# Gated Toeplitz token mixing, then slot experts with attention dispatch and combine

A Trainium2 kernel in raw Bass, and a series of changes to it. Each change is traced through the code, then its result is given.

The kernel handles 16 tiles in three phases: `step` (gated mixing through DFT matmuls, residual and layer norm), `dispatch` (softmax attention into 16 slots) and `combine` (attention back to the tokens and a second norm), with the expert layer between the last two. Each engine runs its own stream, and `steps` unrolls the first and last values of t around a `Fori` loop that treats two tiles per trip. A step works on several tiles at once: offsets such as `has(-1)` and `has(-2)` serve older tiles while `has(1)` prepares the next. Many buffers have two slots chosen by parity, while `res_sb`, `cres`, `mv_sb` and `rstd_sb` have one and the eight PSUM banks are shared between uses. Semaphores, most with counts that grow with t, order the engines against each other, and dependent DVE ops as well.

## The inputs

The reference program's inputs, by name, type and shape:

~~~text
L0_attn_x: float32 [16, 256, 128]
L0_attn_u_w: float32 [128, 384]
L0_attn_u_b: float32 [384]
L0_attn_v_w: float32 [128, 384]
L0_attn_v_b: float32 [384]
L0_attn_o_w: float32 [384, 128]
L0_attn_o_b: float32 [128]
L0_attn_pos_w: float32 [1, 64]
L0_attn_pos_b: float32 [64]
L0_attn_lw0: float32 [64, 64]
L0_attn_lb0: float32 [64]
L0_attn_lw1: float32 [64, 64]
L0_attn_lb1: float32 [64]
L0_attn_lw2: float32 [64, 64]
L0_attn_lb2: float32 [64]
L0_attn_out_w: float32 [64, 384]
L0_attn_out_b: float32 [384]
L0_ffn_slot_query: float32 [1, 16, 128]
L0_ffn_d_Wq: float32 [128, 128]
L0_ffn_d_Wk: float32 [128, 128]
L0_ffn_d_Wv: float32 [128, 128]
L0_ffn_d_Wo: float32 [128, 128]
L0_ffn_d_bq: float32 [128]
L0_ffn_d_bk: float32 [128]
L0_ffn_d_bv: float32 [128]
L0_ffn_d_bo: float32 [128]
L0_ffn_c_Wq: float32 [128, 128]
L0_ffn_c_Wk: float32 [128, 128]
L0_ffn_c_Wv: float32 [128, 128]
L0_ffn_c_Wo: float32 [128, 128]
L0_ffn_c_bq: float32 [128]
L0_ffn_c_bk: float32 [128]
L0_ffn_c_bv: float32 [128]
L0_ffn_c_bo: float32 [128]
L0_ffn_e_ln_g: float32 [16, 128]
L0_ffn_e_ln_b: float32 [16, 128]
L0_ffn_e_W1: float32 [16, 128, 512]
L0_ffn_e_b1: float32 [16, 512]
L0_ffn_e_Wg: float32 [16, 128, 512]
L0_ffn_e_bg: float32 [16, 512]
L0_ffn_e_W2: float32 [16, 512, 128]
L0_ffn_e_b2: float32 [16, 128]
~~~

## The kernel

This version passes the check below. Parts that the changes do not touch are left out, as marked.

~~~python
from contextlib import ExitStack
import numpy as np
import concourse.bass as bass
from concourse import mybir
F32 = mybir.dt.float32
BF16 = mybir.dt.bfloat16
ALU = mybir.AluOpType
ACT = mybir.ActivationFunctionType
AX = mybir.AxisListType
P = 128
B = 16
N = 256
D = 128
CH = 384
NC = CH // P
R = 64
NF = 256
NQ = NF // P
H = 16
DH = D // H
S = 16
HS = H * S
FF = 512
NFC = FF // P
LN_EPS = 1e-5
RMS_EPS = 1e-8
SCALE = float(1.0 / np.sqrt(DH))
SHARED = 10752
PAIRS = B // 2
W_MAIN = {"u_w": CH, "o_w": NC * D, "u_b": NC}
W_SLOT = {"d_Wq": D, "d_WkT": D, "d_Wv": D, "d_Wo": D, "c_Wq": D, "c_Wk": D, "c_Wv": D, "c_Wo": D,
          "slotT": S, "d_bq": 1, "d_bk": 1, "d_bv": 1, "d_bo": 1, "c_bq": 1, "c_bk": 1, "c_bv": 1,
          "ln_gT": S, "ln_bT": S, "b1T": S * NFC, "bgT": S * NFC, "b2T": S}
W_CONST = {"ident": P, "mean": P, "headmask": HS, "diagmask": 2 * D, "pick": S}
W_POS = {"pos_w": R, "pos_b": R, "index": 2, "decay": 2, "part": 3}
ROW_V, ROW_O, ROW_C = 0, CH, CH + D
ROWS = CH + 2 * D
def columns(widths):
    at, out = 0, {}
    for name, width in widths.items():
        out[name] = slice(at, at + width)
        at += width
    return out, at
def later(j, p, k):
    return j + (p + k) // 2, (p + k) % 2
def build(nc, xT, x, v_w, w_main, w_slot, w_const, w_pos, w_lin, rows, dft_t, dft_f, dft_i, experts, out):
# ... lines 47 to 51 left out
    with ctx:
        def sb(name, shape, dt=F32):
            return ctx.enter_context(nc.sbuf_tensor(name, shape, dt))
        def sem(name):
            return ctx.enter_context(nc.semaphore(name))
        shared = sb("shared", [P, SHARED])
        top = [0]
        def phase():
            top[0] = 0
        def part_of(shape):
            n = int(np.prod(shape))
            v = shared[:, top[0]:top[0] + n]
            top[0] += n
            assert top[0] <= SHARED
            if len(shape) == 1:
                return v
            names = "abcd"[:len(shape)]
            return v.rearrange(f"p ({' '.join(names)}) -> p {' '.join(names)}",
                               **dict(zip(names[1:], shape[1:])))
# ... lines 71 to 79 left out
        def main(name):
            return main_sb[:, main_at[name]]
        def slot(name):
            return slot_sb[:, slot_at[name]]
        def const(name):
            return const_sb[:, const_at[name]]
        def pos(name):
            return pos_sb[:, pos_at[name]]
# ... lines 88 to 137 left out
        x1_out = nc.dram_tensor("x1_scratch", (B, P, N), F32, kind="Internal").ap()
        v2_out = nc.dram_tensor("v2_scratch", (B, P, N), F32, kind="Internal").ap()
# ... lines 140 to 186 left out
        bank = [ctx.enter_context(nc.psum_tensor(f"bank{i}", [P, 512], F32)) for i in range(8)]
# ... lines 188 to 202 left out
        s_pms, s_prms, s_half = sem("s_pms"), sem("s_prms"), sem("s_half")
        s_seen = sem("s_seen")
        s_ve, c_ve, e_ve, e_rstd = sem("s_ve"), sem("c_ve"), sem("e_ve"), sem("e_rstd")
        s_dq, s_dqb, s_dA, s_prep, s_pchain2 = sem("s_dq"), sem("s_dqb"), sem("s_dA"), sem("s_prep"), sem("s_pchain2")
        s_vps, s_v, s_sd = sem("s_vps"), sem("s_v"), sem("s_sd")
        s_fwd, s_prod, s_Y = sem("s_fwd"), sem("s_prod"), sem("s_Y")
        s_ups, s_u, s_inv, s_odd, s_y, s_g = (sem("s_ups"), sem("s_u"), sem("s_inv"), sem("s_odd"), sem("s_y"),
                                              sem("s_g"))
        s_ops, s_res, s_bn, s_mv, s_rstd, s_x1 = (sem("s_ops"), sem("s_res"), sem("s_bn"), sem("s_mv"),
                                                  sem("s_rstd"), sem("s_x1"))
        s_xtps, s_x1T, s_v2ps, s_v2 = sem("s_xtps"), sem("s_x1T"), sem("s_v2ps"), sem("s_v2")
        d_sps, d_max, d_mc, d_nb, d_p, d_tps, d_pT = (sem("d_sps"), sem("d_max"), sem("d_mc"), sem("d_nb"),
                                                      sem("d_p"), sem("d_tps"), sem("d_pT"))
# ... lines 216 to 218 left out
        c_sps, c_max, c_sub, c_exp, c_sum, c_rec, c_p = (sem("c_sps"), sem("c_max"), sem("c_sub"), sem("c_exp"),
                                                         sem("c_sum"), sem("c_rec"), sem("c_p"))
        c_tps, c_pT, c_ops, c_res, c_bn, c_mv, c_rstd, c_y = (sem("c_tps"), sem("c_pT"), sem("c_ops"), sem("c_res"),
                                                              sem("c_bn"), sem("c_mv"), sem("c_rstd"), sem("c_y"))
        def wait(eng, semaphore, n):
            if isinstance(n, int) and n <= 0:
                return
            eng.wait_ge(semaphore, n)
        def steps(eng, step, before, after, first, last):
            def one(t):
                step(t // 2, t % 2, lambda k: 0 <= t + k < B)
            lo = (before + 1) // 2
            hi = (B - after) // 2
            for t in range(first, 2 * lo):
                one(t)
            with eng.Fori(lo, hi) as j:
                step(j, 0, lambda k: True)
                step(j, 1, lambda k: True)
            for t in range(2 * hi, last):
                one(t)
        block = ctx.enter_context(nc.Block())
        @block.sync
        def _(sp):
# ... lines 242 to 252 left out
            sp.dma_start(slot_sb[:, :], w_slot).then_inc(l_slot, 16)
            def step(j, p, has):
                t = 2 * j + p
                ja, pa = later(j, p, -2)
                jb, pb = later(j, p, -1)
                if has(0):
                    wait(sp, l_exp[p], 16 * j)
                    sp.dma_start(exp_sb[:, bass.ds(t, 1), :].rearrange("p a f -> p (a f)"),
                                 experts[bass.ds(t, 1), :, :].rearrange("a p f -> p (a f)")).then_inc(l_exp[p], 16)
                if has(0):
                    wait(sp, s_res, t - 1)
                    sp.dma_start(x_sb[:, p, :], x[bass.ds(t, 1), :, :].rearrange("a p n -> p (a n)")
                                 ).then_inc(l_x[p], 16)
                if has(-2):
                    sp.wait_ge(s_v2, t - 1)
                    sp.dma_start(v2_out[bass.ds(2 * ja + pa, 1), :, :].rearrange("a p n -> p (a n)"),
                                 v2_sb[:, pa, :, :].rearrange("p h d -> p (h d)")).then_inc(st_v2[pa], 16)
                if has(2):
                    sp.wait_ge(s_ups, t + 1)
                    sp.dma_start(xT_sb[:, p, :], xT[bass.ds(t + 2, 1), :, :].rearrange("a p n -> p (a n)")
                                 ).then_inc(l_xT[p], 16)
                if has(-1):
                    sp.wait_ge(s_x1, t)
                    sp.dma_start(x1_out[bass.ds(2 * jb + pb, 1), :, :].rearrange("a p n -> p (a n)"),
                                 x1_sb[:, pb, :, :].rearrange("p h d -> p (h d)")).then_inc(st_x1[pb], 16)
                    sp.wait_ge(s_x1T, t)
                    sp.dma_start(x1T_all[:, bass.ds(2 * jb + pb, 1), :].rearrange("p a n -> p (a n)"),
                                 x1T_sb[:, pb, :]).then_inc(st_x1T[pb], 16)
            steps(sp, step, 2, 2, 0, B + 2)
            for p in range(2):
                sp.wait_ge(st_v2[p], 16 * PAIRS)
                sp.wait_ge(st_x1[p], 16 * PAIRS)
            def values(j, p, has):
                t = 2 * j + p
                wait(sp, d_zps, t - 1)
                sp.dma_start(v2_in[:, p, :], v2_out[bass.ds(t, 1), :, :].rearrange("a p n -> p (a n)")
                             ).then_inc(l_v2[p], 16)
            steps(sp, values, 2, 0, 0, B)
            def residuals(j, p, has):
                t = 2 * j + p
                if has(0):
                    wait(sp, c_res, t - 1)
                    sp.dma_start(x1_in[:, p, :], x1_out[bass.ds(t, 1), :, :].rearrange("a p n -> p (a n)")
                                 ).then_inc(l_x1[p], 16)
                if has(-2):
                    ja, pa = later(j, p, -2)
                    sp.wait_ge(c_y, t - 1)
                    sp.dma_start(out[bass.ds(2 * ja + pa, 1), :, :].rearrange("a p n -> p (a n)"),
                                 y_out[:, pa, :, :].rearrange("p h d -> p (h d)")).then_inc(st_out[pa], 16)
            steps(sp, residuals, 2, 0, 0, B + 2)
            for p in range(2):
                sp.wait_ge(st_out[p], 16 * PAIRS)
        @block.tensor
        def _(pe):
            mm = nc.tensor.matmul
            def project_v(j, p):
                for h in range(2):
                    mm(bank[h][:, 0:CH], xT_sb[:, p, h * P:(h + 1) * P], vw_sb[:, :], start=True, stop=False)
                    mm(bank[h][:, 0:CH], ones_bf[:, :], row_parts[:, ROW_V:ROW_V + CH],
                       start=False, stop=True).then_inc(s_vps, 1)
            pe.wait_ge(l_const, 16)
            pe.wait_ge(l_lin, 16)
            for layer in range(4):
# ... lines 316 to 335 left out
                pe.wait_ge(s_pactT, layer + 1)
                w = lin_sb[:, layer * R:(layer + 1) * R] if layer < 3 else lin_sb[:, 3 * R:3 * R + CH]
                for c in range(2):
                    o = bank[5 + c][:, 0:R] if layer < 3 else bank[5 + c][:, 0:CH]
                    mm(o, pactT[:, c, :], w, start=True, stop=True).then_inc(s_plin, 1)
            pe.wait_ge(s_coef, 2)
# ... lines 342 to 349 left out
            def step(j, p, has):
                t = 2 * j + p
                if has(0):
                    pe.wait_ge(s_sd, t + 1)
                    if isinstance(t, int) and t == 0:
                        pe.wait_ge(s_A, 4)
                        pe.wait_ge(l_f, 16)
                    else:
                        pe.wait_ge(s_prod, 4 * t)
                    for q in range(NQ):
# ... lines 360 to 372 left out
                if has(1):
                    jn, pn = later(j, p, 1)
                    pe.wait_ge(l_xT[pn], 16 * (jn + 1))
                    pe.wait_ge(s_v, 2 * t + 2)
                    wait(pe, s_res, t - 1)
                    wait(pe, s_v2, t - 1)
                    project_v(jn, pn)
                if has(0):
# ... lines 381 to 383 left out
                    for c in range(NC):
                        o = bank[2 + c // 2][:, (c % 2) * N:(c % 2 + 1) * N]
                        mm(o, main("u_w")[:, c * P:(c + 1) * P], xT_sb[:, p, :], start=True,
                           stop=True).then_inc(s_ups, 1) if c == NC - 1 else \
                            mm(o, main("u_w")[:, c * P:(c + 1) * P], xT_sb[:, p, :], start=True, stop=True)
                if has(-1):
                    pe.wait_ge(s_g, t)
                    if has(1):
                        pe.wait_ge(s_v, 2 * t + 4)
                    wait(pe, s_res, t - 1)
                    for h in range(2):
                        o = bank[0][:, h * D:(h + 1) * D]
                        for c in range(NC):
                            mm(o, g_sb[:, c, h, :], main("o_w")[:, c * D:(c + 1) * D], start=(c == 0), stop=False)
                        final = mm(o, ones_bf[:, :], row_parts[:, ROW_O:ROW_O + D], start=False, stop=True)
                    final.then_inc(s_ops, 1)
# ... lines 400 to 411 left out
                            final = mm(bank[3][:, c * P:(c + 1) * P], Y_i[:, q, c * P:(c + 1) * P],
                                       dft_i_sb[:, q, 1, :], start=(q == 0), stop=(q == NQ - 1))
                    final.then_inc(s_inv, 1)
                if has(-1):
                    _, pb = later(j, p, -1)
                    pe.wait_ge(s_x1, t)
                    wait(pe, s_v2, t - 1)
                    for h in range(2):
                        final = nc.tensor.transpose(bank[1][:, h * P:(h + 1) * P], x1_sb[:, pb, h, :], ident)
                    final.then_inc(s_xtps, 1)
            steps(pe, step, 2, 2, 0, B + 2)
            def scores(j, p):
                t = 2 * j + p
                wait(pe, d_p, 2 * (t - 1))
                for c in range(2):
                    final = mm(bank[p][:, c * N:(c + 1) * N], dA[:, c * P:(c + 1) * P],
                               x1T_all[:, bass.ds(t, 1), :].rearrange("p a n -> p (a n)"), start=True, stop=True)
                final.then_inc(d_sps, 1)
            for p in range(2):
                pe.wait_ge(st_x1T[p], 16 * PAIRS)
            pe.wait_ge(s_res, B)
            pe.wait_ge(s_v2, B)
            scores(0, 0)
            def dispatch(j, p, has):
                t = 2 * j + p
                if has(1):
                    scores(*later(j, p, 1))
                if has(0):
                    pe.wait_ge(d_p, 2 * t + 2)
                    wait(pe, d_pT, t - 1)
                    for h in range(2):
                        for c in range(2):
                            final = nc.tensor.transpose(bank[2 + p][:, h * HS + c * P:h * HS + (c + 1) * P],
                                                        dP[:, p, c, h * P:(h + 1) * P], ident)
                    final.then_inc(d_tps, 1)
                if has(-1):
                    jb, pb = later(j, p, -1)
                    pe.wait_ge(d_pT, t)
                    pe.wait_ge(l_v2[pb], 16 * (jb + 1))
                    wait(pe, d_z, 2 * (t - 2))
                    for c in range(2):
                        for h in range(2):
                            final = mm(bank[4 + pb][:, c * D:(c + 1) * D], dPT[:, pb, h, c * P:(c + 1) * P],
                                       v2_in[:, pb, h * D:(h + 1) * D],
                                       start=(h == 0), stop=(h == 1))
                    final.then_inc(d_zps, 1)
                if has(-2):
                    _, pa = later(j, p, -2)
                    pe.wait_ge(d_z, 2 * (t - 1))
                    wait(pe, d_o, t - 3)
                    for c in range(2):
                        final = mm(bank[6 + pa][:, 0:S], dZ[:, pa, c, :], const("pick"), start=(c == 0), stop=(c == 1))
                    final.then_inc(d_ops, 1)
            steps(pe, dispatch, 3, 2, 0, B + 2)
            flat = "p s b -> p (s b)"
            pe.wait_ge(d_o, B)
            mm(bank[0][:, 0:S * B], slot("d_Wo"), dOT[:, :, :].rearrange("p b s -> p s b"), start=True,
               stop=True).then_inc(e_pe, 1)
            pe.wait_ge(e_chain, 2)
            mm(bank[1][:, 0:S * B], const("mean"), eo[:, :, :].rearrange(flat), start=True, stop=True).then_inc(e_pe, 1)
# ... lines 472 to 496 left out
            def queries(j, p):
                t = 2 * j + p
                wait(pe, c_q, t)
                mm(bank[0][:, 0:N], slot("c_Wq"), x1T_all[:, bass.ds(t, 1), :].rearrange("p a n -> p (a n)"),
                   start=True, stop=True).then_inc(c_qps, 1)
            queries(0, 0)
            def combine(j, p, has):
                t = 2 * j + p
                if has(0):
# ... lines 506 to 534 left out
                    for h in range(2):
                        o = bank[6 + pa][:, h * D:(h + 1) * D]
                        for c in range(2):
                            mm(o, cPT[:, pa, c, h * P:(h + 1) * P], vo[:, pa, c, :], start=(c == 0), stop=False)
                        final = mm(o, ones_bf[:, :], row_parts[:, ROW_C:ROW_C + D], start=False, stop=True)
                    final.then_inc(c_ops, 1)
            steps(pe, combine, 3, 2, 0, B + 2)
        @block.scalar
        def _(act):
            def silu_v():
                pass
            def v_of(j, p):
                t = 2 * j + p
                for h in range(2):
                    act.wait_ge(s_vps, 2 * t + h + 1)
                    if h == 0:
                        wait(act, s_sd, t)
                    nc.scalar.activation(v_sb[:, h, :], bank[h][:, 0:CH], ACT.Silu).then_inc(s_v, 1)
            v_of(0, 0)
            def step(j, p, has):
                t = 2 * j + p
                if has(-2):
                    ja, pa = later(j, p, -2)
                    act.wait_ge(s_v2ps, t - 1)
                    wait(act, st_v2[pa], 16 * ja)
                    nc.scalar.activation(v2_sb[:, pa, :, :].rearrange("p h d -> p (h d)"), bank[1][:, 256:512],
                                         ACT.Copy).then_inc(s_v2, 1)
                if has(1):
                    v_of(*later(j, p, 1))
                if has(0):
                    act.wait_ge(s_ups, t + 1)
                    wait(act, s_g, t - 1)
                    for c in range(NC):
                        final = nc.scalar.activation(u_sb[:, p, c, :],
                                                     bank[2 + c // 2][:, (c % 2) * N:(c % 2 + 1) * N],
                                                     ACT.Silu, bias=main("u_b")[:, c:c + 1])
                    final.then_inc(s_u, 1)
                    act.wait_ge(s_inv, t + 1)
                    wait(act, s_y, 2 * t)
                    nc.scalar.activation(odd_sb[:, :, :].rearrange("p c n -> p (c n)"), bank[3][:, 0:CH],
                                         ACT.Copy).then_inc(s_odd, 1)
                if has(-1):
                    jb, pb = later(j, p, -1)
                    act.wait_ge(s_xtps, t)
                    wait(act, st_x1T[pb], 16 * jb)
                    nc.scalar.activation(x1T_sb[:, pb, :], bank[1][:, 0:N], ACT.Copy).then_inc(s_x1T, 1)
            steps(act, step, 2, 2, 0, B + 2)
            def dispatch(j, p, has):
                t = 2 * j + p
                if has(0):
                    act.wait_ge(d_nb, t + 1)
                    wait(act, d_tps, t - 1)
                    wait(act, d_rec, t - 1)
                    for c in range(2):
                        nc.scalar.activation(dP[:, p, c, :], bank[p][:, c * N:(c + 1) * N], ACT.Exp,
                                             bias=dnb[:, p, c:c + 1], scale=SCALE,
                                             accum_out=dsum[:, p, c:c + 1]).then_inc(d_p, 1)
                    act.wait_ge(d_tps, t + 1)
                    wait(act, d_zps, t - 1)
                    nc.scalar.activation(dPT[:, p, :, :].rearrange("p h s -> p (h s)"), bank[2 + p][:, :],
                                         ACT.Copy).then_inc(d_pT, 1)
            steps(act, dispatch, 3, 0, 0, B)
            for half in range(2):
                es = slice(half * 8, half * 8 + 8)
                for k, buf in ((0, eu_in), (1, eg_in)):
                    act.wait_ge(e_in, 2 * half + k + 1)
                    v = buf[:, es, :, :].rearrange("p e f b -> p (e f b)")
                    nc.scalar.activation(v, v, ACT.Silu).then_inc(e_act, 1)
            def q_out(j, p):
                t = 2 * j + p
                act.wait_ge(c_qps, t + 1)
                wait(act, c_sps, t - 1)
                nc.scalar.activation(cqT[:, p, :], bank[0][:, 0:N], ACT.Identity, bias=slot("c_bq")).then_inc(c_q, 1)
            q_out(0, 0)
            def combine(j, p, has):
                t = 2 * j + p
                if has(0):
                    act.wait_ge(c_vops, t + 1)
                    wait(act, c_ops, t - 1)
                    nc.scalar.activation(vo[:, p, :, :].rearrange("p c d -> p (c d)"), bank[1][:, 0:2 * D],
                                         ACT.Copy).then_inc(c_vo, 1)
                if has(1):
                    q_out(*later(j, p, 1))
                if has(0):
                    act.wait_ge(c_sub, t + 1)
                    wait(act, c_p, t - 1)
                    nc.scalar.activation(ce[:, p, :, :].rearrange("p h s -> p (h s)"),
                                         cs[:, p, :, :].rearrange("p h s -> p (h s)"), ACT.Exp,
                                         scale=SCALE).then_inc(c_exp, 1)
                if has(-1):
                    _, pb = later(j, p, -1)
                    act.wait_ge(c_tps, t)
                    wait(act, c_ops, t - 2)
                    nc.scalar.activation(cPT[:, pb, :, :].rearrange("p c n -> p (c n)"), bank[4 + pb][:, :],
                                         ACT.Copy).then_inc(c_pT, 1)
            steps(act, combine, 3, 2, 0, B + 1)
        @block.gpsimd
        def _(pool):
            tt = nc.gpsimd.tensor_tensor
            nc.gpsimd.memset(ones_bf[:, :], 1.0).then_inc(s_ones, 1)
            nc.gpsimd.memset(plus_half[:, :], 0.5).then_inc(s_half, 1)
            nc.gpsimd.memset(minus_half[:, :], -0.5).then_inc(s_half, 1)
            pool.wait_ge(s_half, 2)
            for layer in range(4):
                pool.wait_ge(s_pms, layer + 1)
                tt(prms[:, 1, :], prms[:, 0, :], plus_half[:, :], ALU.pow).then_inc(s_prms, 1)
            def sums(j, p):
                t = 2 * j + p
                pool.wait_ge(s_v, 2 * t + 2)
                wait(pool, s_fwd, t - 1)
                tt(vs_sb[:, p, :], v_sb[:, 0, :], v_sb[:, 1, :], ALU.add)
                tt(vd_sb[:, p, :], v_sb[:, 0, :], v_sb[:, 1, :], ALU.subtract).then_inc(s_sd, 1)
            sums(0, 0)
            def step(j, p, has):
                t = 2 * j + p
                if has(-1):
                    _, pb = later(j, p, -1)
                    pool.wait_ge(s_y, 2 * t)
                    pool.wait_ge(s_u, t)
                    wait(pool, s_ops, t - 1)
                    tt(g_sb[:, :, :, :].rearrange("p c h n -> p c (h n)"),
                       y_sb[:, :, :, :].rearrange("p c h n -> p c (h n)"), u_sb[:, pb, :, :],
                       ALU.mult).then_inc(s_g, 1)
                if has(0):
                    wait(pool, s_inv, t)
                    pool.wait_ge(s_prod, 4 * t + 2)
                    tt(Y_r[:, :, :], rr[:, :, :], ii[:, :, :], ALU.subtract).then_inc(s_Y, 1)
                    pool.wait_ge(s_prod, 4 * t + 4)
                    tt(Y_i[:, :, :], ri[:, :, :], ir[:, :, :], ALU.add).then_inc(s_Y, 1)
                if has(-1):
                    pool.wait_ge(s_ve, t)
                    tt(rstd_sb[:, :], ve_sb[:, :], minus_half[:, 0:2], ALU.pow).then_inc(s_rstd, 1)
                if has(1):
                    sums(*later(j, p, 1))
            steps(pool, step, 2, 2, 0, B + 1)
            pool.wait_ge(e_ve, 1)
            tt(erstd.rearrange("p s b -> p (s b)"), eh2.rearrange("p s b -> p (s b)"), minus_half[:, :],
               ALU.pow).then_inc(e_rstd, 1)
            mask = const("headmask").rearrange("p (h s) -> p h s", h=H)
            pool.wait_ge(e_chain, 11)
            def blocks(j, p):
                t = 2 * j + p
                wait(pool, c_sps, t - 1)
                tt(kb[:, p, :, :], ckT[:, bass.ds(t, 1), :].to_broadcast([P, H, S]), mask, ALU.mult).then_inc(c_blk, 1)
                wait(pool, c_vops, t - 1)
                tt(vb[:, p, :, :], cvT[:, bass.ds(t, 1), :].to_broadcast([P, H, S]), mask, ALU.mult).then_inc(c_blk, 1)
            blocks(0, 0)
            def combine(j, p, has):
                t = 2 * j + p
                if has(1):
                    blocks(*later(j, p, 1))
                if has(-2):
                    pool.wait_ge(c_ve, t - 1)
                    tt(rstd_sb[:, :], ve_sb[:, :], minus_half[:, 0:2], ALU.pow).then_inc(c_rstd, 1)
                if has(0):
                    pool.wait_ge(c_rec, t + 1)
                    wait(pool, c_tps, t - 1)
                    tt(cp[:, p, :, :].rearrange("p h (g s) -> p (h g) s", s=S), ce[:, p, :, :],
                       crec[:, p, :].unsqueeze(2).to_broadcast([P, 2 * H, S]), ALU.mult).then_inc(c_p, 1)
            steps(pool, combine, 3, 2, 0, B + 2)
        @block.vector
        def _(dve):
            tt = nc.vector.tensor_tensor
            ts = nc.vector.tensor_scalar
            stt = nc.vector.scalar_tensor_tensor
            copy = nc.vector.tensor_copy
# ... lines 701 to 713 left out
            part = pos("part")[0:3, :]
            ts(row_sum, row_hi[:, :], part[:, 0:1], None, ALU.mult).then_inc(s_rowstep, 1)
            dve.wait_ge(s_rowstep, 8)
            stt(row_sum2, row_mid[:, :], part[:, 1:2], row_sum, ALU.mult,
# ... lines 718 to 721 left out
            def link(ins):
                chain[0] += 1
                ins.then_inc(s_pchain, 1)
                dve.wait_ge(s_pchain, chain[0])
# ... lines 726 to 729 left out
            for layer in range(4):
                link(tt(psq[:, :, :], ph[:, :, :], ph[:, :, :], ALU.mult))
                link(nc.vector.tensor_reduce(pss[:, :], psq[:, :, :], AX.X, ALU.add))
                ts(prms[:, 0, :], pss[:, :], 1.0 / R, None, ALU.mult).then_inc(s_pms, 1)
                dve.wait_ge(s_prms, layer + 1)
                link(ts(prms[:, 2, :], prms[:, 1, :], RMS_EPS, None, ALU.add))
                link(nc.vector.reciprocal(pss[:, :], prms[:, 2, :]))
                wait(dve, s_ptr, 2 * layer)
# ... lines 738 to 743 left out
                if layer == 1:
                    dve.wait_ge(s_dq, 1)
                    link(ts(dqT[:, :], bank[4][:, 0:S], slot("d_bq"), None, ALU.add))
                    tt(dq_blocks[:, :, :], dqT[:, :].unsqueeze(1).to_broadcast([P, H, S]),
                       const("headmask").rearrange("p (h s) -> p h s", h=H), ALU.mult).then_inc(s_dqb, 1)
# ... lines 749 to 753 left out
                for c in range(2):
                    if layer < 3:
                        last = copy(ph[:, c, :], bank[5 + c][:, 0:R])
                        if c == 1:
                            link(last)
                    else:
                        ts(coef[:, c, :], bank[5 + c][:, 0:CH], pos("decay")[:, c:c + 1], None,
                           ALU.mult).then_inc(s_coef, 1)
            dve.wait_ge(s_prep, 1)
            ts(dcs[:, :], dc[:, :], SCALE, None, ALU.mult)
            ts(slot_b[:, :], slot("slotT"), slot("d_bo"), None, ALU.add)
            for part in range(2):
                for q in range(NQ):
# ... lines 767 to 769 left out
            def statistics(src, n, s_src, s_stats, s_mean, s_eps):
                dve.wait_ge(s_src, n + 1)
                for h in range(2):
                    last = nc.vector.bn_stats(st_sb[:, h, :], src[:, h, :])
                last.then_inc(s_stats, 1)
                dve.wait_ge(s_stats, n + 1)
                dve.sem_inc(s_seen, 1)
                for h in range(2):
                    last = nc.vector.bn_aggr(mv_sb[:, h, :], st_sb[:, h, :])
                last.then_inc(s_mean, 1)
                dve.wait_ge(s_mean, n + 1)
                ts(ve_sb[:, :], mv_sb[:, :, 1], LN_EPS, None, ALU.add).then_inc(s_eps, 1)
            def normalise(src, dst, n, s_inverse, s_dst):
                dve.wait_ge(s_inverse, n + 1)
                for h in range(2):
                    last = ts(dst[:, h, :], src[:, h, :], mv_sb[:, h, 0:1], rstd_sb[:, h:h + 1], ALU.subtract,
                              ALU.mult)
                last.then_inc(s_dst, 1)
            def step(j, p, has):
                t = 2 * j + p
                if has(0):
                    dve.wait_ge(s_fwd, t + 1)
                    wait(dve, s_Y, 2 * t)
                    for q in range(NQ):
                        last = tt(rr[:, q, :], bank[4 + q][:, 0:CH], A_r[:, q, :], ALU.mult)
                    last.then_inc(s_prod, 1)
                    for q in range(NQ):
                        last = tt(ii[:, q, :], bank[6 + q][:, 0:CH], A_i[:, q, :], ALU.mult)
                    last.then_inc(s_prod, 1)
                    for q in range(NQ):
                        last = tt(ri[:, q, :], bank[6 + q][:, 0:CH], A_r[:, q, :], ALU.mult)
                    last.then_inc(s_prod, 1)
                    for q in range(NQ):
                        last = tt(ir[:, q, :], bank[4 + q][:, 0:CH], A_i[:, q, :], ALU.mult)
                    last.then_inc(s_prod, 1)
                if has(-1):
                    jb, pb = later(j, p, -1)
                    dve.wait_ge(l_x[pb], 16 * (jb + 1))
                    wait(dve, s_x1, t - 1)
                    dve.wait_ge(s_ops, t)
                    tt(res_sb[:, :, :].rearrange("p h d -> p (h d)"), bank[0][:, 0:2 * D],
                       x_sb[:, pb, :], ALU.add).then_inc(s_res, 1)
                    wait(dve, st_x1[pb], 16 * jb)
                    wait(dve, s_xtps, t - 2)
                    statistics(res_sb, t - 1, s_res, s_bn, s_mv, s_ve)
                    normalise(res_sb, x1_sb[:, pb, :, :], t - 1, s_rstd, s_x1)
                if has(0):
                    dve.wait_ge(s_odd, t + 1)
                    wait(dve, s_g, t)
                    even = bank[2][:, 0:CH].rearrange("p (c n) -> p c n", c=NC)
                    tt(y_sb[:, :, 0, :], even, odd_sb[:, :, :], ALU.add).then_inc(s_y, 1)
                    tt(y_sb[:, :, 1, :], even, odd_sb[:, :, :], ALU.subtract).then_inc(s_y, 1)
            steps(dve, step, 2, 2, 0, B + 1)
            def dispatch(j, p, has):
                t = 2 * j + p
                if has(0):
                    dve.wait_ge(d_sps, t + 1)
                    nc.vector.tensor_reduce(dmax[:, p, :], bank[p][:, :].rearrange("p (c n) -> p c n", c=2), AX.X,
                                            ALU.max).then_inc(d_max, 1)
                    dve.wait_ge(d_max, t + 1)
                    tt(dmc[:, p, :], dmax[:, p, :], dc[:, :], ALU.add).then_inc(d_mc, 1)
                    dve.wait_ge(d_mc, t + 1)
                    stt(dnb[:, p, :], dmc[:, p, :], -SCALE, dcs[:, :], ALU.mult, ALU.add).then_inc(d_nb, 1)
                if has(-1):
                    _, pb = later(j, p, -1)
                    dve.wait_ge(d_p, 2 * t)
                    nc.vector.reciprocal(drec[:, pb, :], dsum[:, pb, :]).then_inc(d_rec, 1)
                    dve.wait_ge(d_rec, t)
                    dve.wait_ge(d_zps, t)
                    wait(dve, d_ops, t - 2)
                    for c in range(2):
                        stt(dZ[:, pb, c, :], bank[4 + pb][:, c * D:(c + 1) * D], drec[:, pb, c:c + 1],
                            const("diagmask")[:, c * D:(c + 1) * D], ALU.mult, ALU.mult).then_inc(d_z, 1)
                if has(-2):
                    ja, pa = later(j, p, -2)
                    dve.wait_ge(d_ops, t - 1)
                    ts(dOT[:, bass.ds(2 * ja + pa, 1), :].rearrange("p a s -> p (a s)"), bank[6 + pa][:, 0:S],
                       slot("d_bv"), None, ALU.add).then_inc(d_o, 1)
            steps(dve, dispatch, 2, 2, 0, B + 2)
            def bcast(ap):
                return ap.unsqueeze(2).to_broadcast([P, ap.shape[1], B])
            en = [0]
            def elink(ins):
                en[0] += 1
                ins.then_inc(e_chain, 1)
                dve.wait_ge(e_chain, en[0])
            def grid(ap):
                return ap.rearrange("p (s b) -> p s b", b=B)
# ... lines 858 to 863 left out
            dve.wait_ge(e_pe, 3)
            ts(eh2[:, :, :], grid(bank[1][:, 0:S * B]), LN_EPS, None, ALU.add).then_inc(e_ve, 1)
            dve.wait_ge(e_rstd, 1)
            elink(tt(eh1[:, :, :], ecen[:, :, :], erstd[:, :, :], ALU.mult))
# ... lines 868 to 885 left out
            dve.wait_ge(e_pe, 7)
            elink(ts(ckT[:, :, :].rearrange("p b s -> p (b s)"), bank[0][:, 0:S * B], slot("c_bk"), None, ALU.add))
            elink(ts(cvT[:, :, :].rearrange("p b s -> p (b s)"), bank[0][:, S * B:2 * S * B], slot("c_bv"), None,
                     ALU.add))
            def combine(j, p, has):
# ... lines 891 to 897 left out
                    tt(cs[:, p, :, :], s, cmax[:, p, :].unsqueeze(2).to_broadcast([P, 2 * H, S]),
                       ALU.subtract).then_inc(c_sub, 1)
                if has(-2):
                    ja, pa = later(j, p, -2)
                    dve.wait_ge(c_ops, t - 1)
                    dve.wait_ge(l_x1[pa], 16 * (ja + 1))
                    wait(dve, c_y, t - 2)
                    tt(cres[:, :, :].rearrange("p h d -> p (h d)"), bank[6 + pa][:, 0:2 * D],
                       x1_in[:, pa, :], ALU.add).then_inc(c_res, 1)
                    wait(dve, st_out[pa], 16 * ja)
                    statistics(cres, t - 2, c_res, c_bn, c_mv, c_ve)
                if has(0):
                    dve.wait_ge(c_exp, t + 1)
                    wait(dve, c_p, t - 1)
                    nc.vector.tensor_reduce(csum[:, p, :], ce[:, p, :, :], AX.X, ALU.add).then_inc(c_sum, 1)
                    dve.wait_ge(c_sum, t + 1)
                    nc.vector.reciprocal(crec[:, p, :], csum[:, p, :]).then_inc(c_rec, 1)
                if has(-2):
                    _, pa = later(j, p, -2)
                    normalise(cres, y_out[:, pa, :, :], t - 2, c_rstd, c_y)
            steps(dve, combine, 3, 2, 0, B + 2)
def constants():
    theta = np.pi * (2 * np.arange(NF) + 1) / (2 * NF)
    centre = np.arange(P) - (N - 1) / 2
    t = np.arange(N)
    dft_f = np.stack([np.cos(np.outer(centre, theta)), -np.sin(np.outer(centre, theta))], 1)
    dft_t = np.stack([np.cos(np.outer(t, theta)), -np.sin(np.outer(t, theta))], 1).reshape(2, P, 2, NF)
    dft_i = np.stack([np.cos(np.outer(theta, centre)), -np.sin(np.outer(theta, centre))], 1) / NF
    row = np.arange(P)
    of_head = (row[:, None] // DH == np.arange(H)[None, :])
    headmask = np.repeat(of_head[:, :, None], S, 2).reshape(P, HS)
    diag = np.stack([(c * (P // S) + row[:, None] // S) == (np.arange(D)[None, :] // DH) for c in range(2)], 1)
    pick = (row[:, None] % S) == np.arange(S)[None, :]
    const = np.concatenate([np.eye(P), np.full((P, P), 1.0 / D), headmask, diag.reshape(P, 2 * D), pick], 1)
    decay = np.float32(0.99) ** t.astype(np.float32)
    f = lambda a: np.ascontiguousarray(a, dtype=np.float32)
    return dict(dft_f=f(dft_f), dft_t=f(dft_t.transpose(1, 0, 2, 3)),
                dft_i=f(dft_i.reshape(NQ, P, 2, P).transpose(1, 0, 2, 3)), const=f(const),
                index=f(t.reshape(2, P).T), decay=f(decay.reshape(2, P).T), part=f(row[:, None] == np.arange(3)))
def kernel(**inputs):
    import concourse.bacc as bacc
# ... lines 939 to 944 left out
    arrays = {
# ... lines 946 to 955 left out
        "w_const": c["const"],
        "w_pos": cat(np.broadcast_to(a["attn_pos_w"], (P, R)), np.broadcast_to(a["attn_pos_b"][None], (P, R)),
                     c["index"], c["decay"], c["part"]),
        "w_lin": np.concatenate([cat(a["attn_lw0"], a["attn_lw1"], a["attn_lw2"], a["attn_out_w"]),
                                 cat(a["attn_lb0"][None], a["attn_lb1"][None], a["attn_lb2"][None],
                                     a["attn_out_b"][None])], 0),
        "rows": np.broadcast_to(cat(a["attn_v_b"][None], a["attn_o_b"][None], a["ffn_c_bo"][None]), (3, ROWS)),
# ... lines 963 to 968 left out
    args = [nc.dram_tensor(k, v.shape, F32, kind="ExternalInput").ap() for k, v in arrays.items()]
    args.append(nc.dram_tensor("out", (B, P, N), F32, kind="ExternalOutput").ap())
# ... lines 971 to 975 left out
~~~

## The check

Each version is built for the chip and then run in the instruction-level simulator with its race detector on. The run must end, and the outputs must be finite and agree with the reference within bounds. A version can fail by a data race (a PSUM bank conflict among them), a semaphore race, a deadlock, NaN or inf, wrong values, a read of memory that it has not written, or a refusal by the build. The simulator fills memory that was never written with NaN and refuses most reads of bytes that still belong to an earlier tile.

## Change 1, to the kernel above

~~~diff
--- before.py
+++ after.py
@@ -227,7 +227,7 @@
         def steps(eng, step, before, after, first, last):
             def one(t):
                 step(t // 2, t % 2, lambda k: 0 <= t + k < B)
-            lo = (before + 1) // 2
+            lo = before // 2
             hi = (B - after) // 2
             for t in range(first, 2 * lo):
                 one(t)
@@ -278,7 +278,7 @@
                     sp.wait_ge(s_x1T, t)
                     sp.dma_start(x1T_all[:, bass.ds(2 * jb + pb, 1), :].rearrange("p a n -> p (a n)"),
                                  x1T_sb[:, pb, :]).then_inc(st_x1T[pb], 16)
-            steps(sp, step, 2, 2, 0, B + 2)
+            steps(sp, step, 4, 2, 0, B + 2)
             for p in range(2):
                 sp.wait_ge(st_v2[p], 16 * PAIRS)
                 sp.wait_ge(st_x1[p], 16 * PAIRS)
@@ -287,7 +287,7 @@
                 wait(sp, d_zps, t - 1)
                 sp.dma_start(v2_in[:, p, :], v2_out[bass.ds(t, 1), :, :].rearrange("a p n -> p (a n)")
                              ).then_inc(l_v2[p], 16)
-            steps(sp, values, 2, 0, 0, B)
+            steps(sp, values, 4, 0, 0, B)
             def residuals(j, p, has):
                 t = 2 * j + p
                 if has(0):
@@ -299,7 +299,7 @@
                     sp.wait_ge(c_y, t - 1)
                     sp.dma_start(out[bass.ds(2 * ja + pa, 1), :, :].rearrange("a p n -> p (a n)"),
                                  y_out[:, pa, :, :].rearrange("p h d -> p (h d)")).then_inc(st_out[pa], 16)
-            steps(sp, residuals, 2, 0, 0, B + 2)
+            steps(sp, residuals, 4, 0, 0, B + 2)
             for p in range(2):
                 sp.wait_ge(st_out[p], 16 * PAIRS)
         @block.tensor
@@ -419,7 +419,7 @@
                     for h in range(2):
                         final = nc.tensor.transpose(bank[1][:, h * P:(h + 1) * P], x1_sb[:, pb, h, :], ident)
                     final.then_inc(s_xtps, 1)
-            steps(pe, step, 2, 2, 0, B + 2)
+            steps(pe, step, 4, 2, 0, B + 2)
             def scores(j, p):
                 t = 2 * j + p
                 wait(pe, d_p, 2 * (t - 1))
@@ -462,7 +462,7 @@
                     for c in range(2):
                         final = mm(bank[6 + pa][:, 0:S], dZ[:, pa, c, :], const("pick"), start=(c == 0), stop=(c == 1))
                     final.then_inc(d_ops, 1)
-            steps(pe, dispatch, 3, 2, 0, B + 2)
+            steps(pe, dispatch, 4, 2, 0, B + 2)
             flat = "p s b -> p (s b)"
             pe.wait_ge(d_o, B)
             mm(bank[0][:, 0:S * B], slot("d_Wo"), dOT[:, :, :].rearrange("p b s -> p s b"), start=True,
@@ -538,7 +538,7 @@
                             mm(o, cPT[:, pa, c, h * P:(h + 1) * P], vo[:, pa, c, :], start=(c == 0), stop=False)
                         final = mm(o, ones_bf[:, :], row_parts[:, ROW_C:ROW_C + D], start=False, stop=True)
                     final.then_inc(c_ops, 1)
-            steps(pe, combine, 3, 2, 0, B + 2)
+            steps(pe, combine, 4, 2, 0, B + 2)
         @block.scalar
         def _(act):
             def silu_v():
@@ -578,7 +578,7 @@
                     act.wait_ge(s_xtps, t)
                     wait(act, st_x1T[pb], 16 * jb)
                     nc.scalar.activation(x1T_sb[:, pb, :], bank[1][:, 0:N], ACT.Copy).then_inc(s_x1T, 1)
-            steps(act, step, 2, 2, 0, B + 2)
+            steps(act, step, 4, 2, 0, B + 2)
             def dispatch(j, p, has):
                 t = 2 * j + p
                 if has(0):
@@ -593,7 +593,7 @@
                     wait(act, d_zps, t - 1)
                     nc.scalar.activation(dPT[:, p, :, :].rearrange("p h s -> p (h s)"), bank[2 + p][:, :],
                                          ACT.Copy).then_inc(d_pT, 1)
-            steps(act, dispatch, 3, 0, 0, B)
+            steps(act, dispatch, 4, 0, 0, B)
             for half in range(2):
                 es = slice(half * 8, half * 8 + 8)
                 for k, buf in ((0, eu_in), (1, eg_in)):
@@ -627,7 +627,7 @@
                     wait(act, c_ops, t - 2)
                     nc.scalar.activation(cPT[:, pb, :, :].rearrange("p c n -> p (c n)"), bank[4 + pb][:, :],
                                          ACT.Copy).then_inc(c_pT, 1)
-            steps(act, combine, 3, 2, 0, B + 1)
+            steps(act, combine, 4, 2, 0, B + 1)
         @block.gpsimd
         def _(pool):
             tt = nc.gpsimd.tensor_tensor
@@ -666,7 +666,7 @@
                     tt(rstd_sb[:, :], ve_sb[:, :], minus_half[:, 0:2], ALU.pow).then_inc(s_rstd, 1)
                 if has(1):
                     sums(*later(j, p, 1))
-            steps(pool, step, 2, 2, 0, B + 1)
+            steps(pool, step, 4, 2, 0, B + 1)
             pool.wait_ge(e_ve, 1)
             tt(erstd.rearrange("p s b -> p (s b)"), eh2.rearrange("p s b -> p (s b)"), minus_half[:, :],
                ALU.pow).then_inc(e_rstd, 1)
@@ -691,7 +691,7 @@
                     wait(pool, c_tps, t - 1)
                     tt(cp[:, p, :, :].rearrange("p h (g s) -> p (h g) s", s=S), ce[:, p, :, :],
                        crec[:, p, :].unsqueeze(2).to_broadcast([P, 2 * H, S]), ALU.mult).then_inc(c_p, 1)
-            steps(pool, combine, 3, 2, 0, B + 2)
+            steps(pool, combine, 4, 2, 0, B + 2)
         @block.vector
         def _(dve):
             tt = nc.vector.tensor_tensor
@@ -819,7 +819,7 @@
                     even = bank[2][:, 0:CH].rearrange("p (c n) -> p c n", c=NC)
                     tt(y_sb[:, :, 0, :], even, odd_sb[:, :, :], ALU.add).then_inc(s_y, 1)
                     tt(y_sb[:, :, 1, :], even, odd_sb[:, :, :], ALU.subtract).then_inc(s_y, 1)
-            steps(dve, step, 2, 2, 0, B + 1)
+            steps(dve, step, 4, 2, 0, B + 1)
             def dispatch(j, p, has):
                 t = 2 * j + p
                 if has(0):
@@ -845,7 +845,7 @@
                     dve.wait_ge(d_ops, t - 1)
                     ts(dOT[:, bass.ds(2 * ja + pa, 1), :].rearrange("p a s -> p (a s)"), bank[6 + pa][:, 0:S],
                        slot("d_bv"), None, ALU.add).then_inc(d_o, 1)
-            steps(dve, dispatch, 2, 2, 0, B + 2)
+            steps(dve, dispatch, 4, 2, 0, B + 2)
             def bcast(ap):
                 return ap.unsqueeze(2).to_broadcast([P, ap.shape[1], B])
             en = [0]
@@ -915,7 +915,7 @@
                 if has(-2):
                     _, pa = later(j, p, -2)
                     normalise(cres, y_out[:, pa, :, :], t - 2, c_rstd, c_y)
-            steps(dve, combine, 3, 2, 0, B + 2)
+            steps(dve, combine, 4, 2, 0, B + 2)
 def constants():
     theta = np.pi * (2 * np.arange(NF) + 1) / (2 * NF)
     centre = np.arange(P) - (N - 1) / 2
~~~

The change computes `lo` in `steps` as `before // 2` and passes 4 as `before` at every printed call. Two things are to be checked: whether every `steps` call still peels enough tiles that `has` may return True throughout its `Fori` body, and whether the steps at `t` of 2 and 3, unrolled with integer `t`, issue the same waits and increments as the loop body would.

Each printed call passes 4, so `lo` is 4 // 2 = 2: t of 0 to 3 run unrolled and `Fori` starts at t = 4. An offset of -2 there gives 2, inside the range. With `after` = 2, `hi` is 7 and the body ends at t = 13, where SP's `has(2)` reaches 15, below 16. With `after` = 0, `hi` is 8 and the body ends at t = 15; `values` does not consult `has`, `residuals` asks `has(0)` and `has(-2)`, and ACT's `dispatch` asks only `has(0)`. A constant True is correct throughout.

At t = 2 and 3, `one` calls the step with j = 1 and p = 0 or 1, the pair that loop trip j = 1 would use. `later(1, 0, -2)` is (0, 0) and `later(1, 1, -2)` is (0, 1) either way. `has` is true for offsets -2 to 2, as t + k lies in 0 to 5. PE's `t == 0` test fails, leaving `pe.wait_ge(s_prod, 4 * t)` with 8 and 12. `wait` drops only integers of 0 or less, such as `wait(dve, s_xtps, t - 2)` at t = 2, which any semaphore already meets. Increments stay one set per t.

Verdict: it passes the check.

Result: the version passed the check.

## Change 2, to the kernel above

~~~diff
--- before.py
+++ after.py
@@ -805,7 +805,6 @@
                 if has(-1):
                     jb, pb = later(j, p, -1)
                     dve.wait_ge(l_x[pb], 16 * (jb + 1))
-                    wait(dve, s_x1, t - 1)
                     dve.wait_ge(s_ops, t)
                     tt(res_sb[:, :, :].rearrange("p h d -> p (h d)"), bank[0][:, 0:2 * D],
                        x_sb[:, pb, :], ALU.add).then_inc(s_res, 1)
@@ -901,7 +900,6 @@
                     ja, pa = later(j, p, -2)
                     dve.wait_ge(c_ops, t - 1)
                     dve.wait_ge(l_x1[pa], 16 * (ja + 1))
-                    wait(dve, c_y, t - 2)
                     tt(cres[:, :, :].rearrange("p h d -> p (h d)"), bank[6 + pa][:, 0:2 * D],
                        x1_in[:, pa, :], ALU.add).then_inc(c_res, 1)
                     wait(dve, st_out[pa], 16 * ja)
~~~

The change drops two DVE waits, on `s_x1` before `res_sb` is written and on `c_y` before `cres` is written. Two things are to be checked: whether the wait on `s_ops` already places the write of `res_sb` after the previous tile's `normalise`, and whether the waits left in `combine` place the write of `cres` after the previous tile's `normalise`, the last steps included.

PE raises `s_ops` to t in its step t. In step t - 1 it stood at `pe.wait_ge(s_x1, t)` before the transposes, there a wait for t - 1. `s_x1` takes that value on the second op of `normalise` for tile t - 2, behind the first in DVE's strict FIFO. So `dve.wait_ge(s_ops, t)` covers the reads of `res_sb`, also at t = 16, where PE's step 15 waited for 15.

`cres` is a single buffer. DVE's step 15 ends with `normalise` of tile 13, which reads `cres` and raises `c_y` to 14. At t = 16 `has(0)` is false; the addition for tile 14 writes `cres` after `c_ops` 15 and eight loads on `l_x1[0]`. `c_ops` announces PE's product of `cPT` and `vo`. The load was issued after `c_res` 13, tile 12's addition. Tile 13's own `c_res`, `c_bn` and `c_mv` all precede its `normalise`.

The Trainium skill, "VectorE: DVE Perf Modes", calls the flush between DVE ops a start-to-start gap, not a data-visibility fence. The write of `cres` therefore races with `normalise`'s read.

Verdict: it fails with a data race.

Result: the version failed with a data race.

~~~text
RaceCondition: Single-core race (core 0)
WRITE(shared) without proper synchronization with prior op READ(shared) which is DVE instruction #655, but this WRITE is only synchronized with DVE instructions through #654.
Prior Instruction I-2593 : DVE TensorScalarPtr wait:S[c_rstd]>=14 out=[dt.float32@shared_set+6656:[[10752, 128], [1, 128]]] in=[dt.float32@shared_set+6144:[[10752, 128], [1, 128]], dt.float32@mv_sb_set:[[4, 128], [1, 1]], dt.float32@rstd_sb_set:[[2, 128], [1, 1]]] op0=AluOpType.subtract reverse0=False op1=AluOpType.mult reverse1=False apply_transpose=False is_tensor_scalar_addr=False is_scalar_tensor_tensor=False is_tensor_tensor_scan=False negate_second_output=False 
[cut]
~~~

## Change 3, to the kernel above

~~~diff
--- before.py
+++ after.py
@@ -388,9 +388,7 @@
                             mm(o, main("u_w")[:, c * P:(c + 1) * P], xT_sb[:, p, :], start=True, stop=True)
                 if has(-1):
                     pe.wait_ge(s_g, t)
-                    if has(1):
-                        pe.wait_ge(s_v, 2 * t + 4)
-                    wait(pe, s_res, t - 1)
+                    wait(pe, s_v, 2 * t + 4) if has(1) else None
                     for h in range(2):
                         o = bank[0][:, h * D:(h + 1) * D]
                         for c in range(NC):
~~~

The change drops the PE wait on `s_res` before the output projection into `bank[0]` and rewrites the conditional wait on `s_v` as one line. Two things are to be checked: whether the rewritten line waits on `s_v` in the same steps for the same count, and whether earlier PE waits place these matmuls after DVE's previous read of `bank[0]` in every step, including those without `project_v`.

The new line calls `wait(pe, s_v, 2 * t + 4)` where `has(1)` is true and yields `None` elsewhere. `wait` skips only integers of 0 or less; under `has(-1)` t is at least 1, so the count is at least 6. In the `Fori` body `has` is always true and the count is no Python integer, so `eng.wait_ge` is issued. The steps and counts are those of the old `if`: 32 at t = 14, nothing at 15 and 16.

DVE's addition for tile t - 2 reads `bank[0]` and raises `s_res` to t - 1. Up to t = 14, PE passes `wait(pe, s_res, t - 1)` ahead of `project_v`, earlier in the same step and for the same count. At t = 15 and 16 that block is absent, but PE's preceding step held its transposes behind `pe.wait_ge(s_x1, t)`, for 14 and 15. DVE raises `s_x1` to n + 1 only after `dve.wait_ge(s_src, n + 1)` in `statistics`, where `s_src` is `s_res`. So `s_res` had reached 14 and 15, which is t - 1 in each case, before these matmuls.

Verdict: it passes the check.

Result: the version passed the check.

## Change 4, to the kernel above

~~~diff
--- before.py
+++ after.py
@@ -805,7 +805,6 @@
                 if has(-1):
                     jb, pb = later(j, p, -1)
                     dve.wait_ge(l_x[pb], 16 * (jb + 1))
-                    wait(dve, s_x1, t - 1)
                     dve.wait_ge(s_ops, t)
                     tt(res_sb[:, :, :].rearrange("p h d -> p (h d)"), bank[0][:, 0:2 * D],
                        x_sb[:, pb, :], ALU.add).then_inc(s_res, 1)
~~~

The change drops the DVE wait on `s_x1` that preceded the addition into `res_sb` in `step`. Two things are to be checked: whether the wait on `s_ops` that remains implies that the previous tile's `normalise` has finished reading `res_sb`, and whether `mv_sb` and `rstd_sb` are rewritten for the new tile only after that `normalise` has read them.

DVE writes `res_sb` for tile t - 1 behind `dve.wait_ge(s_ops, t)`. PE raises `s_ops` once per step from t = 1, so count t comes from its step t. In step t - 1 PE stood at `pe.wait_ge(s_x1, t)` before the transposes, there a wait for t - 1, and everything later on PE is held behind it. `s_x1` reaches t - 1 on the second op of `normalise` for tile t - 2; the first op precedes it in DVE's strict FIFO. At t = 2 PE's step 1 waited for 1, and at t = 16 its step 15 waited for 15. Both reads of `res_sb` are finished when the addition starts, and at t = 1 there is no older tile.

`mv_sb` is rewritten by `bn_aggr`, which follows the addition on DVE and waits for `s_stats` first. `rstd_sb` is rewritten by Pool after `pool.wait_ge(s_ve, t)`, a count raised by the `ve_sb` op behind `bn_aggr`. Both therefore come after the addition, which itself starts with `s_x1` at t - 1, when the older `normalise` has read its scalars.

Verdict: it passes the check.

Result: the version passed the check.
